# A change to a kernel

A Trainium2 kernel in raw Bass. Each change is traced through the code before it is run; then its result is given, and at the end why.

## The inputs

From the reference program:

~~~python
kernel_name = 'mk_conv_attn_hybrid_d2_conv_nhwc768_r4_b21587'
~~~

The reference program's inputs, by name, type and shape:

~~~text
x: float32 [16, 16, 16, 192]
L0_conv_W1: float32 [48, 192]
L0_conv_b1: float32 [48]
L0_conv_W2: float32 [192, 48]
L0_conv_b2: float32 [192]
L1_attn_Wq: float32 [192, 192]
L1_attn_bq: float32 [192]
L1_attn_Wk: float32 [192, 16]
L1_attn_bk: float32 [16]
L1_attn_Wv: float32 [192, 16]
L1_attn_bv: float32 [16]
L1_ffn_gate_w: float32 [8, 192]
L1_ffn_gate_bank: float32 [8, 192, 384]
L1_ffn_up_bank: float32 [8, 192, 384]
L1_ffn_down_bank: float32 [8, 384, 192]
~~~

## The kernel

This version passes the check below. Parts that the changes do not touch are left out, as marked.

~~~python
from contextlib import ExitStack
import concourse.bass as bass
from concourse import mybir
F32 = mybir.dt.float32
F32R = mybir.dt.float32r
I32 = mybir.dt.int32
U32 = mybir.dt.uint32
ALU = mybir.AluOpType
ACT = mybir.ActivationFunctionType
AX = mybir.AxisListType
P = 128
IMAGES, SIDE, C = 16, 16, 192
SEQ = SIDE * SIDE
TOKENS = IMAGES * SEQ
DH = 48
DP = 64
CB = C - P
HEADS, HD = 12, 16
QW = C + 3 * HD
KC, VC = C, C + 2 * HD
EXPERTS, HID = 8, 384
TILES = TOKENS // P
QT = 4
QUADS = TILES // QT
# ... lines 25 to 31 stand in the diff
EPS = 1e-5
SCALE = HD ** -0.5
def quad(i, s):
    return RING * i + s
def made(n):
    return n + 1 + RING
def freed(n):
    return n + 1
def bcast(ap, axis, n):
    v = ap.unsqueeze(axis)
    shape = list(v.shape)
# ... lines 43 to 52 stand in the diff
            return whole.enter_context(nc.sbuf_tensor(name, shape, dt))
        wa_hi = keep("wa_hi", [P, EXPERTS, 2 * HID], F32R)
        wa_lo = keep("wa_lo", [P, EXPERTS, 2 * HID], F32R)
        wb_hi = keep("wb_hi", [P, EXPERTS, 2 * HID], F32R)
        wb_lo = keep("wb_lo", [CB, EXPERTS, 2 * HID], F32R)
# ... lines 58 to 76 stand in the diff
    def sb(self, name, shape, dt=F32):
        return self.stack.enter_context(self.nc.sbuf_tensor(f"{self.phase}_{name}", shape, dt))
    def ps(self, name, shape):
        return self.stack.enter_context(self.nc.psum_tensor(f"{self.phase}_{name}", shape, F32))
    def sem(self, name):
        return self.stack.enter_context(self.nc.semaphore(f"{self.phase}_{name}"))
def conv_phase(nc, xs, mean, rstd, x_tiles, xT, w1, w2, lowpass, wgu, wa_hi, wa_lo, ytab, eye, ident):
    with ExitStack() as stack:
        a = Scope(nc, stack, "conv")
        w1a, w1b = a.sb("w1a", [P, DH]), a.sb("w1b", [CB + 1, DH])
        w2s = a.sb("w2s", [P, C])
# ... lines 88 to 94 stand in the diff
        stats, mv = a.sb("stats", [P, RING, QT, 6]), a.sb("mv", [P, RING, QT, 2])
        vtmp, half = a.sb("vtmp", [P, RING, QT]), a.sb("half", [P, 1])
        ps_w1, ps_f = a.ps("ps_w1", [P, RING, 512]), a.ps("ps_f", [P, RING, 512])
# ... lines 98 to 104 stand in the diff
        w1_done, fft_done, w2_done = a.sem("w1_done"), a.sem("fft_done"), a.sem("w2_done")
        gelu_done, abs_done, hi_done = a.sem("gelu_done"), a.sem("abs_done"), a.sem("hi_done")
        added, stats_done, mv_done = a.sem("added"), a.sem("stats_done"), a.sem("mv_done")
# ... lines 108 to 110 left out
        with nc.Block() as block:
            @block.sync
            def _(sp):
                sp.dma_start(w1a[:], w1[0:P, :]).then_inc(consts_in, 16)
                sp.dma_start(w1b[:], w1[P:C + 1, :]).then_inc(consts_in, 16)
                def load(i, s):
                    q = quad(i, s)
# ... lines 118 to 125 stand in the diff
                    sp.dma_start(stage[:, s], wgu[0:P, q, :]).then_inc(stage_in[s], 16)
                load(0, 0)
                sp.dma_start(lp[:], lowpass.rearrange("(h p) s -> p h s", p=P)).then_inc(consts_in, 16)
                sp.dma_start(w2s[0:DH + 1, :], w2).then_inc(consts_in, 16)
# ... lines 130 to 137 stand in the diff
                        load(i, s)
                        load_weights(i, s)
            @block.tensor
            def _(pe):
# ... lines 142 to 147 left out
                def in_product(i, s):
                    q = quad(i, s)
                    pe.wait_ge(xt_in[s], 32 * i + 32)
                    pe.wait_ge(gelu_done, freed(q))
                    for t in range(QT):
                        at = ps_w1[:, s, t * DH:(t + 1) * DH]
                        nc.tensor.matmul(at, xta[:, s, bass.ts(t, P)], w1a[:], start=True, stop=False)
                        last = nc.tensor.matmul(at, xtb[:, s, bass.ts(t, P)], w1b[:], start=False, stop=True)
                    last.then_inc(w1_done, 1)
                def lowpass_product(i, s):
                    q = quad(i, s)
                    pe.wait_ge(gelu_done, made(q))
                    pe.wait_ge(abs_done, freed(q))
                    for h in range(2):
                        last = nc.tensor.matmul(ps_f[:, s, 0:SEQ], g[:, s, h].rearrange("p m d -> p (m d)"),
                                                lp[:, h, :], start=(h == 0), stop=(h == 1))
                    last.then_inc(fft_done, 1)
                def out_product(i, s):
                    q = quad(i, s)
                    pe.wait_ge(abs_done, made(q))
                    pe.wait_ge(added, freed(q))
                    for m in range(2):
                        k = slice(DP * m, DP * m + DH + 1)
                        for h in range(2):
                            last = nc.tensor.matmul(ps_c[:, s, m, h * C:(h + 1) * C], yt[k, s, bass.ts(h, P)],
                                                    w2s[k, :], start=True, stop=True)
                    last.then_inc(w2_done, 1)
# ... lines 175 to 184 left out
                last = QUADS // RING - 1
# ... lines 186 to 189 left out
            def _(act):
# ... lines 191 to 195 left out
                def gelu(i, s):
                    q = quad(i, s)
                    act.wait_ge(w1_done, made(q))
                    act.wait_ge(fft_done, freed(q))
# ... lines 200 to 202 left out
                def magnitude(i, s):
                    q = quad(i, s)
                    act.wait_ge(fft_done, made(q))
                    act.wait_ge(w2_done, freed(q))
                    nc.scalar.activation(yt[:, s, :], ps_f[:, s, 0:SEQ], ACT.Abs,
                                         bias=y_bias[:, 0:1]).then_inc(abs_done, 1)
                def split(i, s):
                    act.wait_ge(stage_in[s], 16 * i + 16)
                    nc.scalar.activation(wa_hi[:, quad(i, s), :], stage[:, s], ACT.Copy).then_inc(hi_done, 1)
# ... lines 212 to 222 left out
                last = QUADS // RING - 1
# ... lines 224 to 226 left out
            def _(pool):
# ... lines 228 to 234 left out
                def split(i, s):
# ... lines 236 to 238 left out
                    nc.gpsimd.tensor_tensor(wa_lo[:, q, :], stage[:, s], wa_hi[:, q, :].bitcast(F32),
                                            ALU.subtract).then_inc(lo_done, 1)
# ... lines 241 to 249 left out
                last = QUADS // RING - 1
                split(last, 1)
                deviation(last, 0)
                deviation(last, 1)
            @block.vector
            def _(dve):
                nc.vector.memset(xtb[CB:CB + 1, :, :], 1.0).then_inc(bias_row, 1)
                dve.sem_inc(added, RING)
                dve.sem_inc(stats_done, RING)
# ... lines 259 to 273 stand in the diff
def row_statistics(nc, dve, q, s, xs, stats, mv, written, stats_done, mv_done, pow_done, mean_done, dve_turn):
    dve.wait_ge(written, made(q))
    dve.sem_inc(dve_turn, 1)
    for t in range(QT):
        ins = nc.vector.bn_stats(stats[:, s, t, :], xs[:, QT * q + t, :])
    ins.then_inc(stats_done, 1)
    dve.wait_ge(stats_done, made(q))
    dve.wait_ge(pow_done, freed(q))
    dve.wait_ge(mean_done, freed(q))
# ... lines 283 to 286 left out
def row_deviation(nc, pool, q, s, mv, vtmp, half, mean, rstd, mv_done, eps_done, pow_done, mean_done, pool_turn):
    pool.wait_ge(mv_done, made(q))
    pool.sem_inc(pool_turn, 1)
    nc.gpsimd.tensor_scalar(vtmp[:, s, :], mv[:, s, :, 1], EPS, None, ALU.add).then_inc(eps_done, 1)
    nc.gpsimd.tensor_copy(mean[:, bass.ts(q, QT)], mv[:, s, :, 0]).then_inc(mean_done, 1)
# ... lines 292 to 295 left out
def normalise(nc, dve, q, s, xs, mean, rstd, xn, tr_done, xn_done):
    dve.wait_ge(tr_done, freed(q))
    for t in range(QT):
        at = QT * q + t
        ins = nc.vector.tensor_scalar(xn[:, s, t, :], xs[:, at, :], mean[:, bass.ds(at, 1)],
                                      rstd[:, bass.ds(at, 1)], ALU.subtract, ALU.mult)
    ins.then_inc(xn_done, 1)
def transposes(nc, pe, q, s, xn, eye, ps_a, ps_b, xn_done, ev_done, tr_done):
    pe.wait_ge(xn_done, made(q))
    pe.wait_ge(ev_done, freed(q))
    for t in range(QT):
        nc.tensor.transpose(ps_a[:, s, bass.ts(t, P)], xn[:, s, t, 0:P], eye[:])
        ins = nc.tensor.transpose(ps_b[0:CB, s, bass.ts(t, P)], xn[:, s, t, P:C], eye[:])
    ins.then_inc(tr_done, 1)
def evacuate(nc, act, q, s, ps_a, ps_b, xa, xb, tr_done, used, ev_done):
    act.wait_ge(tr_done, made(q))
# ... lines 312 to 318 stand in the diff
        cos_t, sin_t = a.sb("cos_t", [P, QT, 24]), a.sb("sin_t", [P, QT, 24])
        xn = a.sb("xn", [P, RING, QT, C])
# ... lines 321 to 332 left out
        zero = a.sb("zero", [P, ROW])
        ps_a, ps_b = a.ps("ps_a", [P, RING, 512]), a.ps("ps_b", [P, RING, 512])
        ps_q = a.ps("ps_q", [P, RING, 2, 512])
        consts_in, stored, filled, bias_row = a.sem("consts_in"), a.sem("stored"), a.sem("filled"), a.sem("bias_row")
# ... lines 337 to 342 left out
        pv_done, res_done = a.sem("pv_done"), a.sem("res_done")
# ... lines 344 to 346 left out
        last = QUADS // RING - 1
        with nc.Block() as block:
            @block.sync
            def _(sp):
                sp.dma_start(wqa[:], wqkv[0:P, :]).then_inc(consts_in, 16)
                sp.dma_start(wqb[:], wqkv[P:C + 1, :]).then_inc(consts_in, 16)
                for h in range(2):
# ... lines 354 to 379 stand in the diff
                pe.sem_inc(qkv_done, RING)
                pe.wait_ge(consts_in, 6 * 16)
                pe.wait_ge(bias_row, 1)
                def turn(i, s):
                    transposes(nc, pe, quad(i, s), s, xn, eye, ps_a, ps_b, xn_done, ev_done, tr_done)
                def project(i, s):
                    q = quad(i, s)
                    pe.wait_ge(ev_done, made(q))
                    pe.wait_ge(cp_done, freed(q))
                    for t in range(QT):
                        at = ps_q[:, s, t // 2, (t % 2) * QW:(t % 2 + 1) * QW]
                        nc.tensor.matmul(at, xa[:, s, bass.ts(t, P)], wqa[:], start=True, stop=False)
                        ins = nc.tensor.matmul(at, xb[:, s, bass.ts(t, P)], wqb[:], start=False, stop=True)
# ... lines 393 to 404 stand in the diff
                act.sem_inc(ev_done, RING)
                act.sem_inc(cp_done, RING)
                act.sem_inc(ex_done, RING)
                act.sem_inc(hi_done, RING)
                def out_of_psum(i, s):
                    evacuate(nc, act, quad(i, s), s, ps_a, ps_b, xa, xb, tr_done, qkv_done, ev_done)
                def copy_qkv(i, s):
                    q = quad(i, s)
                    act.wait_ge(qkv_done, made(q))
                    act.wait_ge(prod_done, freed(q))
                    act.wait_ge(pv_done, freed(q))
                    for h in range(2):
                        ins = nc.scalar.activation(qkv[:, s, 2 * h:2 * h + 2, :],
                                                   ps_q[:, s, h, 0:2 * QW].rearrange("p (t c) -> p t c", t=2), ACT.Copy)
                    ins.then_inc(cp_done, 1)
                def exponential(i, s):
                    q = quad(i, s)
                    act.wait_ge(diff_done, made(q))
                    nc.scalar.activation(ex[:, s], diff[:, s], ACT.Exp, scale=SCALE).then_inc(ex_done, 1)
                def split(i, s):
# ... lines 425 to 433 stand in the diff
                with act.Fori(0, last) as i:
                    quad_work(i, 0, True)
                    quad_work(i, 1, True)
                quad_work(last, 0, True)
                quad_work(last, 1, False)
            @block.gpsimd
            def _(pool):
                for c in (lo_done, pow_done, eps_done, mean_done, kk_done, pv_done):
                    pool.sem_inc(c, RING)
                nc.gpsimd.memset(zero[:], 0.0).then_inc(filled, 1)
# ... lines 444 to 446 left out
                def rotate_key(i, s):
                    q = quad(i, s)
                    pool.wait_ge(cp_done, made(q))
                    pool.wait_ge(prod_done, freed(q))
                    pool.sem_inc(pool_turn, 1)
                    nc.gpsimd.tensor_tensor(ka[:], qkv[:, s, :, KC:KC + 24], cos_t[:], ALU.mult)
                    nc.gpsimd.tensor_tensor(kb[:], qkv[:, s, :, KC + 8:KC + 32], sin_t[:], ALU.mult).then_inc(rope_step, 1)
                    pool.wait_ge(rope_step, 3 * q + 1)
                    nc.gpsimd.tensor_tensor(kr[:], ka[:], kb[:], ALU.add).then_inc(rope_step, 1)
                    pool.wait_ge(rope_step, 3 * q + 2)
                    nc.gpsimd.tensor_tensor(kc[:], kr[:, :, 0:HD], cos_t[:, :, 0:HD], ALU.mult)
                    nc.gpsimd.tensor_tensor(kd[:], kr[:, :, 8:8 + HD], sin_t[:, :, 0:HD], ALU.mult).then_inc(rope_step, 1)
                    pool.wait_ge(rope_step, 3 * q + 3)
                    nc.gpsimd.tensor_tensor(kk[:, s], kc[:], kd[:], ALU.subtract).then_inc(kk_done, 1)
                def split(i, s):
# ... lines 462 to 464 left out
                    nc.gpsimd.tensor_tensor(wb_lo[:, q, :], stage[0:CB, s], wb_hi[0:CB, q, :].bitcast(F32),
                                            ALU.subtract).then_inc(lo_done, 1)
                def weigh_value(i, s):
                    q = quad(i, s)
                    pool.wait_ge(wt_done, made(q))
                    pool.wait_ge(res_done, freed(q))
                    pool.sem_inc(pool_turn, 1)
                    w = wt[:, s].rearrange("p (t h) -> p t h", t=QT)
                    for h in range(2):
                        t = slice(2 * h, 2 * h + 2)
                        ins = nc.gpsimd.tensor_tensor(pv[:, s, t], bcast(w[:, t, :], 3, HD),
# ... lines 476 to 495 left out
            def _(dve):
# ... lines 497 to 502 left out
                def scores(i, s):
                    q = quad(i, s)
                    dve.wait_ge(kk_done, made(q))
                    for h in range(2):
                        t = slice(2 * h, 2 * h + 2)
                        ins = nc.vector.tensor_tensor(
# ... lines 509 to 512 left out
                    nc.vector.tensor_reduce(score[:, s], prod[:].rearrange("p t h d -> p (t h) d"), AX.X,
                                            ALU.add).then_inc(score_done, 1)
                    dve.wait_ge(score_done, made(q))
                    nc.vector.tensor_tensor(diff[:, s], score[:, s], score[:, s], ALU.subtract).then_inc(diff_done, 1)
                def weights(i, s):
                    q = quad(i, s)
                    dve.wait_ge(ex_done, made(q))
                    nc.vector.tensor_scalar(den[:, s], ex[:, s], float(HEADS), None, ALU.mult).then_inc(den_done, 1)
# ... lines 521 to 523 left out
                    dve.wait_ge(pv_done, freed(q))
                    nc.vector.tensor_tensor(wt[:, s], den[:, s], rec[:, s], ALU.mult).then_inc(wt_done, 1)
                def residual(i, s):
                    q = quad(i, s)
                    dve.wait_ge(pv_done, made(q))
                    at = xs[:, bass.ts(q, QT), :]
                    nc.vector.tensor_tensor(at, at, pv[:, s].rearrange("p t h d -> p t (h d)"),
                                            ALU.add).then_inc(res_done, 1)
# ... lines 532 to 543 left out
                residual(last, 0)
                weights(last, 1)
                residual(last, 1)
def routing_phase(nc, xs, mean, rstd, eye, gate, tri, iotas, row_tiles, down, wd_hi, wd_lo,
                  idx_map, tile_col, tile_exp):
    E, T = EXPERTS, TILES
    with ExitStack() as stack:
        a = Scope(nc, stack, "route")
        ga, gb = a.sb("ga", [P, E]), a.sb("gb", [CB, E])
        trit = a.sb("trit", [P, P])
        ones = a.sb("ones", [P, P])
        io = a.sb("io", [P, MAPW])
# ... lines 556 to 564 stand in the diff
        lg, pr, tmp, m1, m2, tmp2 = (a.sb(n, [P, T, E]) for n in ("lg", "pr", "tmp", "m1", "m2", "tmp2"))
        both, gates, base = a.sb("both", [P, T, E]), a.sb("gates", [P, T, E]), a.sb("base", [P, T, E])
        tot, inc = a.sb("tot", [P, E, T]), a.sb("inc", [P, E, T])
# ... lines 568 to 579 stand in the diff
        ps_t, ps_m = a.ps("ps_t", [P, 512]), a.ps("ps_m", [P, 512])
        consts_in, gates_out = a.sem("consts_in"), a.sem("gates_out")
# ... lines 582 to 587 left out
        chosen, counted = a.sem("chosen"), a.sem("counted")
        gates_done = a.sem("gates_done")
# ... lines 590 to 596 stand in the diff
                for s in range(RING):
                    sp.sem_inc(rows_out[s], 32)
                for dst, src in consts:
                    sp.dma_start(dst[:], src).then_inc(consts_in, 16)
                def load_weights(i, s):
                    q = quad(i, s)
                    sp.wait_ge(lo_done, freed(q))
                    sp.dma_start(stage[:, s].rearrange("p (k c) -> p k c", k=3),
                                 down[q].rearrange("(k p) c -> p k c", p=P)).then_inc(stage_in[s], 16)
                def store(i, s):
                    q = quad(i, s)
                    sp.wait_ge(xn_done, made(q))
                    sp.dma_start(row_tiles[:, bass.ts(q, QT), 0:C], xn[:, s]).then_inc(rows_out[s], 16)
                    sp.dma_start(row_tiles[:, bass.ts(q, QT), C:GC], xn[:, s, :, P:C]).then_inc(rows_out[s], 16)
# ... lines 611 to 616 left out
                for s in range(RING):
                    sp.wait_ge(rows_out[s], 32 * (QUADS // RING + 1))
                sp.wait_ge(gates_out, 16)
            @block.gpsimd
            def _(pool):
                pool.sem_inc(lo_done, RING)
                nc.gpsimd.memset(ones[:], 1.0).then_inc(filled, 1)
                def split(i, s):
# ... lines 625 to 627 left out
                    nc.gpsimd.tensor_tensor(wd_lo[:, q, :], stage[:, s], wd_hi[:, q, :].bitcast(F32),
                                            ALU.subtract).then_inc(lo_done, 1)
# ... lines 630 to 633 left out
            def _(act):
                act.sem_inc(ev_done, RING)
                act.sem_inc(hi_done, RING)
                with act.Fori(0, QUADS // RING) as i:
                    for s in range(RING):
# ... lines 639 to 641 left out
                        nc.scalar.activation(wd_hi[:, q, :], stage[:, s], ACT.Copy).then_inc(hi_done, 1)
# ... lines 643 to 645 left out
            def _(pe):
# ... lines 647 to 651 left out
                def gate_product(i, s):
                    q = quad(i, s)
                    pe.wait_ge(ev_done, made(q))
                    for t in range(QT):
                        at = ps_g[:, bass.ds((QT * q + t) * E, E)]
# ... lines 657 to 672 left out
                nc.tensor.matmul(ps_t[:, 0:T * E], ones[:], flat, start=True, stop=True).then_inc(counted, 1)
# ... lines 674 to 685 left out
            def _(dve):
# ... lines 687 to 694 left out
                def then(ins):
                    ins.then_inc(chain, 1)
                    count[0] += 1
                    dve.wait_ge(chain, count[0])
                tt2, ts = nc.vector.tensor_tensor, nc.vector.tensor_scalar
                def reduce(dst, src, op):
                    then(nc.vector.tensor_reduce(dst, src, AX.X, op))
# ... lines 702 to 704 left out
                dve.wait_ge(gate_done, QUADS + RING)
# ... lines 706 to 708 left out
                tt2(lg[:], logits, over(mx), ALU.subtract).then_inc(diff_done, 1)
# ... lines 710 to 725 left out
                tt2(both[:], m1[:], m2[:], ALU.add).then_inc(chosen, 1)
# ... lines 727 to 733 left out
                tt2(gates[:], tmp[:], tmp2[:], ALU.add).then_inc(gates_done, 1)
# ... lines 735 to 739 left out
                then(tt2(tot[:], inc[:], tot[:], ALU.subtract))
                then(tt2(base[:], ps_p[:, 0:T * E].rearrange("p (t e) -> p t e", e=E), off[:], ALU.add))
                then(tt2(base[:], base[:], tot[:].rearrange("p e t -> p t e"), ALU.add))
                tt2(tmp[:], m1[:], base[:], ALU.mult)
                then(tt2(tmp2[:], m2[:], base[:], ALU.mult))
                nc.vector.tensor_reduce(pos[:, 0, :], tmp[:], AX.X, ALU.add)
                reduce(pos[:, 1, :], tmp2[:], ALU.add)
                then(nc.vector.tensor_copy(posi[:], pos[:]))
                ts(keyi[:, 0], posi[:], 7, None, ALU.arith_shift_right)
                then(ts(keyi[:, 1], posi[:], P - 1, None, ALU.bitwise_and))
                then(nc.vector.tensor_copy(keyb[:], keyi[:]))
                def hot(n, t, k, ring):
# ... lines 752 to 758 stand in the diff
                with dve.Fori(1, T) as t:
# ... lines 760 to 767 stand in the diff
                then(tt2(gc[:], ge[:], bcast(ce[:], 1, TILES_MAX), ALU.mult))
                e_j, start_j, a_j, b_j, c_j, d_j, v_j, w_j = (tt[:, k, :] for k in range(8))
                nc.vector.tensor_reduce(e_j, ge[:], AX.X, ALU.add)
                reduce(start_j, gc[:], ALU.add)
                ts(v_j, e_j, float(E), None, ALU.is_lt)
# ... lines 773 to 802 stand in the diff
        silu_done, hid_done = a.sem("silu_done"), a.sem("hid_done")
        h_hi_done, h_lo_done, y_done = a.sem("h_hi_done"), a.sem("h_lo_done"), a.sem("y_done")
        N = TILES_MAX
        with nc.Block() as block:
            @block.gpsimd
            def _(pool):
# ... lines 809 to 849 stand in the diff
                    pe.sem_inc(c, RING)
                def expert(i, r):
                    return pe.value_load(tile_exp[0:1, bass.ds(XR * i + r, 1)], min_val=0, max_val=EXPERTS - 1)
                def turn_x(i, r):
                    j, n, slot = XR * i + r, i + r // XR, r % XR
                    pe.wait_ge(gathered[slot], 16 * n + 16)
                    pe.wait_ge(x_lob_done, j + RING)
                    nc.tensor.transpose(ps_x[:, 0:P], xt[:, slot, 0:P], eye[:])
                    nc.tensor.transpose(ps_x[:, P:2 * P], xt[:, slot, P:GC], eye[:]).then_inc(xt_done, 1)
                def product(i, r, e, dst, col, read, done):
# ... lines 860 to 862 left out
                    pe.wait_ge(read, freed(j))
                    at = dst[:, s, 0:HID]
# ... lines 865 to 870 left out
                    nc.tensor.matmul(at, hb[0:CB, :], wb_lo[:, e, w], start=False, stop=True).then_inc(done, 1)
# ... lines 872 to 878 left out
                def down_product(i, r, e):
                    j, s = XR * i + r, r % RING
                    pe.wait_ge(h_lo_done, made(j))
                    pe.wait_ge(y_done, freed(j))
                    at = ps_y[:, s, 0:C]
# ... lines 884 to 894 left out
                def step(i, r, more=True):
# ... lines 896 to 916 left out
            def _(act):
                for c in (x_hi_done, silu_done, h_hi_done, y_done):
                    act.sem_inc(c, RING)
                def x_high(i, r):
                    j, s = XR * i + r, r % RING
                    act.wait_ge(xt_done, made(j))
                    act.wait_ge(up_done, freed(j))
                    nc.scalar.activation(x_hi[:, s, :], ps_x[:, 0:2 * P], ACT.Copy).then_inc(x_hi_done, 1)
                def silu(i, r):
                    j, s = XR * i + r, r % RING
                    act.wait_ge(gate_done, made(j))
                    act.wait_ge(hid_done, freed(j))
                    nc.scalar.activation(sg[:, s, :], ps_g[:, s, 0:HID], ACT.Silu).then_inc(silu_done, 1)
                def h_high(i, r):
                    j, s = XR * i + r, r % RING
                    act.wait_ge(ht_done, made(j))
                    act.wait_ge(y_mm, freed(j))
                    nc.scalar.activation(h_hi[:, s, :], ps_h[:, 0:HID], ACT.Copy).then_inc(h_hi_done, 1)
                def weigh(i, r):
# ... lines 936 to 943 stand in the diff
                for r in range(1, XR + 1):
# ... lines 945 to 959 stand in the diff
                    h_high(n, r - 1)
                    if r + 1 < XR:
# ... lines 962 to 968 stand in the diff
                for c in (x_lo_done, x_lob_done, hid_done, h_lo_done):
                    dve.sem_inc(c, RING)
                def x_low(i, r):
                    j, s = XR * i + r, r % RING
                    dve.wait_ge(x_hi_done, made(j))
                    dve.wait_ge(up_done, freed(j))
                    nc.vector.tensor_tensor(x_lo[:, s, :], ps_x[:, 0:P], x_hi[:, s, 0:P].bitcast(F32),
                                            ALU.subtract).then_inc(x_lo_done, 1)
                    b = x_hi[CB:P, s, P:2 * P]
                    nc.vector.tensor_tensor(b, ps_x[CB:P, P:2 * P], b.bitcast(F32), ALU.subtract).then_inc(x_lob_done, 1)
                def hidden(i, r):
# ... lines 980 to 982 left out
                    dve.wait_ge(ht_done, freed(j))
                    nc.vector.tensor_tensor(hid[:, s, :], ps_u[:, s, 0:HID], sg[:, s, :], ALU.mult).then_inc(hid_done, 1)
                def h_low(i, r):
                    j, s = XR * i + r, r % RING
                    dve.wait_ge(h_hi_done, made(j))
                    dve.wait_ge(y_mm, freed(j))
                    nc.vector.tensor_tensor(h_lo[:, s, :], ps_h[:, 0:HID], h_hi[:, s, :].bitcast(F32),
                                            ALU.subtract).then_inc(h_lo_done, 1)
# ... lines 991 to 993 left out
                with dve.Fori(0, N // XR - 1) as i:
# ... lines 995 to 998 left out
                n = N // XR - 1
                for r in range(1, XR):
                    h_low(n, r - 1)
                    if r + 1 < XR:
# ... lines 1003 to 1013 stand in the diff
    from concourse import mybir as mb
    from concourse.bass_utils import run_bass_kernel_spmd as run
    f = np.float32
    get = {k: np.asarray(v) for k, v in inputs.items()}
    x = get["x"].reshape(TOKENS, C)
    line = int((SIDE * SIDE * 0.25) ** 0.5 // 2)
    mask = np.zeros((SIDE, SIDE))
    mask[SIDE // 2 - line:SIDE // 2 + line, SIDE // 2 - line:SIDE // 2 + line] = 1.0
    unit = np.eye(SEQ).reshape(SEQ, SIDE, SIDE)
    spec = np.fft.fftshift(np.fft.fft2(unit, norm="forward"), axes=(-2, -1)) * mask
    low = np.fft.ifft2(np.fft.ifftshift(spec, axes=(-2, -1)), norm="forward").real.reshape(SEQ, SEQ)
    inv = (1.0 / 10000.0 ** (np.arange(0, HD, 2, dtype=f) / f(HD))).astype(f)
    ang = np.arange(SEQ, dtype=f)[:, None] * inv[None, :]
# ... lines 1027 to 1040 stand in the diff
    rows = lambda *v: np.ascontiguousarray(np.concatenate(v, 0))
    wk, bk = get["L1_attn_Wk"], get["L1_attn_bk"]
    wqkv = rows(np.concatenate([get["L1_attn_Wq"], wk, wk, get["L1_attn_Wv"]], 1),
                np.concatenate([get["L1_attn_bq"], bk, bk, get["L1_attn_bv"]])[None, :])
    arrays = {
        "x": np.ascontiguousarray(x),
        "xT": np.ascontiguousarray(x.T),
        "w1": rows(get["L0_conv_W1"].T, get["L0_conv_b1"][None, :]),
        "w2": rows(get["L0_conv_W2"].T, get["L0_conv_b2"][None, :]),
        "lowpass": low.astype(f),
        "wqkv": wqkv,
        "cos": np.concatenate([cos, cos, cos], 1),
# ... lines 1053 to 1069 left out
~~~

## The check

Each version is built for the chip and then run in the instruction-level simulator with its race detector on. The run must end, and the outputs must be finite and agree with the reference within bounds. A version can fail by a data race, a semaphore race, a deadlock, NaN or inf, wrong values, a read of memory that it has not written, or a refusal by the build. The simulator fills memory that was never written with NaN and refuses most reads of bytes that still belong to an earlier tile. The race detector takes semaphore waits and drains, with what follows from them, as order. Queue order serves between TensorE's matmuls and transposes, except in the row-tile case below; on another engine it does not order a compute instruction's write after an earlier compute instruction's read, whatever the distance. It also counts as data races, when nothing orders them, two engines on one PSUM bank and 32-partition quadrant, reads included; two matmuls from different row tiles of one tiling mode into one bank and quadrant; and two Pool instructions in which different Q7 cores both read or both write the same 16 partitions, the cores being counted from each operand's start partition. A wait on an engine's compute instruction covers its earlier compute instructions. Most reads of SBUF or PSUM bytes last written under another tensor's name are refused, padding included.

## Change 1, to the kernel above

~~~diff
--- before.py
+++ after.py
@@ -25,7 +25,8 @@
 RING = 2
 SLOTS = 32
 MAPW = EXPERTS * SLOTS
-XR = 4
+YR = 3
+XR = 6
 TILES_MAX = -(-(2 * TOKENS // P + EXPERTS - 1) // XR) * XR
 GC = C + CB
 ROW = GC + 8
@@ -43,10 +44,9 @@
     shape[axis] = n
     return v.broadcast_to(shape)
 def program(nc, x, xT, w1, w2, lowpass, wqkv, cos, sin, gate, wgu, down, tri, ident, iotas, ytab, out):
-    acc = nc.dram_tensor("acc", [TOKENS + P, C], F32)
+    chosen_rows = nc.dram_tensor("chosen_rows", [2 * TOKENS + (EXPERTS + 2) * P, C], F32)
     rows = nc.dram_tensor("rows", [TOKENS + P, ROW], F32)
     x_tiles = x.rearrange("(t p) c -> p t c", p=P)
-    acc_tiles = acc[0:TOKENS, :].rearrange("(t p) c -> p t c", p=P)
     row_tiles = rows[0:TOKENS, :].rearrange("(t p) c -> p t c", p=P)
     with ExitStack() as whole:
         def keep(name, shape, dt=F32):
@@ -58,19 +58,16 @@
         wd_hi = keep("wd_hi", [P, EXPERTS, 3 * C], F32R)
         wd_lo = keep("wd_lo", [P, EXPERTS, 3 * C], F32R)
         eye = keep("eye", [P, P])
-        idx_map = keep("idx_map", [P, MAPW + 1], I32)
+        idx_map = keep("idx_map", [P, MAPW + 2, 2], I32)
         tile_col = keep("tile_col", [P, TILES_MAX], I32)
         tile_exp = keep("tile_exp", [P, TILES_MAX], I32)
-        tokens_scope = ExitStack()
-        xs = tokens_scope.enter_context(nc.sbuf_tensor("xs", [P, TILES, C], F32))
-        mean = tokens_scope.enter_context(nc.sbuf_tensor("mean", [P, TILES], F32))
-        rstd = tokens_scope.enter_context(nc.sbuf_tensor("rstd", [P, TILES], F32))
+        xs = keep("xs", [P, TILES, C])
+        mean, rstd = keep("mean", [P, TILES]), keep("rstd", [P, TILES])
         conv_phase(nc, xs, mean, rstd, x_tiles, xT, w1, w2, lowpass, wgu, wa_hi, wa_lo, ytab, eye, ident)
-        attention_phase(nc, xs, mean, rstd, eye, wqkv, cos, sin, acc_tiles, acc, rows, wgu, wb_hi, wb_lo)
+        attention_phase(nc, xs, mean, rstd, eye, wqkv, cos, sin, rows, wgu, wb_hi, wb_lo)
         routing_phase(nc, xs, mean, rstd, eye, gate, tri, iotas, row_tiles, down, wd_hi, wd_lo,
                       idx_map, tile_col, tile_exp)
-        tokens_scope.close()
-        expert_phase(nc, eye, rows, acc, out, wa_hi, wa_lo, wb_hi, wb_lo, wd_hi, wd_lo, idx_map, tile_col, tile_exp)
+        expert_phase(nc, xs, eye, rows, chosen_rows, out, wa_hi, wa_lo, wb_hi, wb_lo, wd_hi, wd_lo, idx_map, tile_col, tile_exp)
 class Scope:
     def __init__(self, nc, stack, phase):
         self.nc, self.stack, self.phase = nc, stack, phase
@@ -88,7 +85,6 @@
         lp = a.sb("lp", [P, 2, SEQ])
         y_bias = a.sb("y_bias", [P, 1])
         xta, xtb = a.sb("xta", [P, RING, QT * P]), a.sb("xtb", [CB + 1, RING, QT * P])
-        xin = a.sb("xin", [P, RING, QT, C])
         g = a.sb("g", [P, RING, 2, 2, DP])
         yt = a.sb("yt", [P, RING, SEQ])
         stage = a.sb("stage", [P, RING, 2 * HID])
@@ -98,7 +94,7 @@
         ps_c = a.ps("ps_c", [P, RING, 2, 512])
         consts_in = a.sem("consts_in")
         xt_in = [a.sem(f"xt_in{s}") for s in range(RING)]
-        x_in = [a.sem(f"x_in{s}") for s in range(RING)]
+        x_in = [a.sem(f"x_in{s}") for s in range(4)]
         stage_in = [a.sem(f"stage_in{s}") for s in range(RING)]
         filled = a.sem("filled")
         bias_row = a.sem("bias_row")
@@ -118,8 +114,6 @@
                     sp.wait_ge(w1_done, freed(q))
                     sp.dma_start(xta[:, s, :], xT[0:P, bass.ts(q, QT * P)]).then_inc(xt_in[s], 16)
                     sp.dma_start(xtb[0:CB, s, :], xT[P:C, bass.ts(q, QT * P)]).then_inc(xt_in[s], 16)
-                    sp.wait_ge(added, freed(q))
-                    sp.dma_start(xin[:, s], x_tiles[:, bass.ts(q, QT), :]).then_inc(x_in[s], 16)
                 def load_weights(i, s):
                     q = quad(i, s)
                     sp.wait_ge(lo_done, freed(q))
@@ -130,8 +124,11 @@
                 sp.dma_start(w2s[DP:DP + DH + 1, :], w2).then_inc(consts_in, 16)
                 sp.dma_start(y_bias[:], ytab).then_inc(consts_in, 16)
                 sp.dma_start(eye[:], ident).then_inc(consts_in, 16)
+                load(0, 1)
+                for k, x_part in enumerate(x_in):
+                    part = slice(k * TILES // 4, (k + 1) * TILES // 4)
+                    sp.dma_start(xs[:, part, :], x_tiles[:, part, :]).then_inc(x_part, 16)
                 load_weights(0, 0)
-                load(0, 1)
                 load_weights(0, 1)
                 with sp.Fori(1, QUADS // RING) as i:
                     for s in range(RING):
@@ -259,15 +256,15 @@
                 dve.sem_inc(mv_done, RING)
                 def finish(i, s):
                     q = quad(i, s)
-                    dve.wait_ge(x_in[s], 16 * i + 16)
                     dve.wait_ge(w2_done, made(q))
                     for m in range(2):
+                        at = xs[:, bass.ts(2 * q + m, 2), :]
                         ins = nc.vector.tensor_tensor(
-                            xs[:, bass.ts(2 * q + m, 2), :],
-                            ps_c[:, s, m, 0:2 * C].rearrange("p (h c) -> p h c", h=2),
-                            xin[:, s, 2 * m:2 * m + 2, :], ALU.add)
+                            at, ps_c[:, s, m, 0:2 * C].rearrange("p (h c) -> p h c", h=2), at, ALU.add)
                     ins.then_inc(added, 1)
                     row_statistics(nc, dve, q, s, xs, stats, mv, added, stats_done, mv_done, pow_done, mean_done, dve_turn)
+                for x_part in x_in:
+                    dve.wait_ge(x_part, 16)
                 with dve.Fori(0, QUADS // RING) as i:
                     for s in range(RING):
                         finish(i, s)
@@ -312,7 +309,7 @@
     act.wait_ge(used, freed(q))
     nc.scalar.activation(xa[:, s, :], ps_a[:, s, :], ACT.Copy)
     nc.scalar.activation(xb[0:CB, s, :], ps_b[0:CB, s, :], ACT.Copy).then_inc(ev_done, 1)
-def attention_phase(nc, xs, mean, rstd, eye, wqkv, cos, sin, acc_tiles, acc, rows, wgu, wb_hi, wb_lo):
+def attention_phase(nc, xs, mean, rstd, eye, wqkv, cos, sin, rows, wgu, wb_hi, wb_lo):
     with ExitStack() as stack:
         a = Scope(nc, stack, "attn")
         wqa, wqb = a.sb("wqa", [P, QW]), a.sb("wqb", [CB + 1, QW])
@@ -354,26 +351,18 @@
                     sp.dma_start(cos_t[:, 2 * h:2 * h + 2, :], cos.rearrange("(h p) d -> p h d", p=P)).then_inc(consts_in, 16)
                     sp.dma_start(sin_t[:, 2 * h:2 * h + 2, :], sin.rearrange("(h p) d -> p h d", p=P)).then_inc(consts_in, 16)
                 sp.wait_ge(filled, 2)
-                sp.dma_start(acc[TOKENS:TOKENS + P, :], zero[:, 0:C]).then_inc(stored, 16)
                 sp.dma_start(rows[TOKENS:TOKENS + P, :], zero[:]).then_inc(stored, 16)
                 def load_weights(i, s):
                     q = quad(i, s)
                     sp.wait_ge(lo_done, freed(q))
                     sp.dma_start(stage[0:CB, s], wgu[P:C, q, :]).then_inc(stage_in[s], 16)
                     sp.dma_start(stage[CB:P, s], wgu[P:C, q, :]).then_inc(stage_in[s], 16)
-                def store(i, s):
-                    q = quad(i, s)
-                    sp.wait_ge(res_done, made(q))
-                    sp.dma_start(acc_tiles[:, bass.ts(q, QT), :], xs[:, bass.ts(q, QT), :]).then_inc(stored, 16)
                 load_weights(0, 0)
                 load_weights(0, 1)
                 with sp.Fori(1, QUADS // RING) as i:
                     for s in range(RING):
                         load_weights(i, s)
-                        store(i - 1, s)
-                store(last, 0)
-                store(last, 1)
-                sp.wait_ge(stored, 16 * (QUADS + 2))
+                sp.wait_ge(stored, 16)
             @block.tensor
             def _(pe):
                 pe.sem_inc(tr_done, RING)
@@ -393,12 +382,12 @@
                     ins.then_inc(qkv_done, 1)
                 turn(0, 0)
                 with pe.Fori(0, last) as i:
+                    project(i, 0)
                     turn(i, 1)
-                    project(i, 0)
+                    project(i, 1)
                     turn(i + 1, 0)
-                    project(i, 1)
+                project(last, 0)
                 turn(last, 1)
-                project(last, 0)
                 project(last, 1)
             @block.scalar
             def _(act):
@@ -425,9 +414,9 @@
                     act.wait_ge(stage_in[s], 32 * i + 32)
                     nc.scalar.activation(wb_hi[:, quad(i, s), :], stage[:, s], ACT.Copy).then_inc(hi_done, 1)
                 def quad_work(i, s, more):
+                    copy_qkv(i, s)
                     if more:
                         out_of_psum(i + (s + 1) // RING, (s + 1) % RING)
-                    copy_qkv(i, s)
                     split(i, s)
                     exponential(i, s)
                 out_of_psum(0, 0)
@@ -556,9 +545,10 @@
         desc = a.sb("desc", [P, T, E])
         off = a.sb("off", [P, T, E])
         first = a.sb("first", [P, E, T])
-        idp = a.sb("idp", [P, T])
+        idp = a.sb("idp", [P, 2, T])
         step = a.sb("step", [P, SLOTS])
-        pad = a.sb("pad", [P, 2])
+        pad = a.sb("pad", [P, 5])
+        last_col = a.sb("last_col", [P, TILES_MAX])
         xn = a.sb("xn", [P, RING, QT, C])
         xa, xb = a.sb("xa", [P, RING, QT * P]), a.sb("xb", [CB, RING, QT * P])
         stage = a.sb("stage", [P, RING, 3 * C])
@@ -568,12 +558,12 @@
         red = a.sb("red", [P, 12, T])
         pos, keyb = a.sb("pos", [P, 2, T]), a.sb("keyb", [P, 2, 2, T])
         posi, keyi = a.sb("posi", [P, 2, T], I32), a.sb("keyi", [P, 2, 2, T], I32)
-        cnt = a.sb("cnt", [P, E, SLOTS])
         ce, cum = a.sb("ce", [P, E]), a.sb("cum", [P, E])
         ge, gc = a.sb("ge", [P, TILES_MAX, E]), a.sb("gc", [P, TILES_MAX, E])
         tt = a.sb("tt", [P, 8, TILES_MAX])
         hot_b = a.sb("hot_b", [P, RING, P], F32R)
         hot_a = a.sb("hot_a", [P, RING, MAPW], F32R)
+        cnt = m1[:].rearrange("p t e -> p (t e)").rearrange("p (e k) -> p e k", e=E)
         slot_v, slot_t = base[:].rearrange("p t e -> p (t e)"), both[:].rearrange("p t e -> p (t e)")
         ps_a, ps_b = a.ps("ps_a", [P, RING, 512]), a.ps("ps_b", [P, RING, 512])
         ps_g, ps_p = a.ps("ps_g", [P, 512]), a.ps("ps_p", [P, 512])
@@ -590,7 +580,7 @@
         hot_done, map_done = a.sem("hot_done"), a.sem("map_done")
         last = QUADS // RING - 1
         consts = [(ga, gate[0:P, :]), (gb, gate[P:C, :]), (trit, tri)] + [
-            (dst, src) for dst, src in zip((io, desc, off, first, idp, step, pad), iotas)]
+            (dst, src) for dst, src in zip((io, desc, off, first, idp, step, pad, last_col), iotas)]
         with nc.Block() as block:
             @block.sync
             def _(sp):
@@ -752,7 +742,7 @@
                     if n is not None:
                         dve.wait_ge(map_done, n - 1)
                     ts(hot_b[:, ring, :], io[:, 0:P], keyb[:, 1, k, bass.ds(t, 1)], None, ALU.is_equal)
-                    ts(hot_a[:, ring, :], io[:], keyb[:, 0, k, bass.ds(t, 1)], idp[:, bass.ds(t, 1)],
+                    ts(hot_a[:, ring, :], io[:], keyb[:, 0, k, bass.ds(t, 1)], idp[:, k, bass.ds(t, 1)],
                        ALU.is_equal, ALU.mult).then_inc(hot_done, 1)
                 hot(None, 0, 0, 0)
                 hot(None, 0, 1, 1)
@@ -760,8 +750,8 @@
                     hot(2 * t, t, 0, 0)
                     hot(2 * t + 1, t, 1, 1)
                 tot_e = inc[:, :, T - 1]
-                then(tt2(cnt[:], bcast(tot_e, 2, SLOTS), bcast(step[:], 1, E), ALU.is_gt))
-                reduce(ce[:], cnt[:], ALU.add)
+                then(tt2(cnt, bcast(tot_e, 2, SLOTS), bcast(step[:], 1, E), ALU.is_gt))
+                reduce(ce[:], cnt, ALU.add)
                 then(nc.vector.tensor_tensor_scan(cum[:], ones[:, 0:E], ce[:], 0.0, ALU.mult, ALU.add))
                 J = io[:, 0:TILES_MAX]
                 then(tt2(ge[:], bcast(J, 2, E), bcast(cum[:], 1, TILES_MAX), ALU.is_ge))
@@ -773,30 +763,45 @@
                 then(tt2(a_j, J, start_j, ALU.subtract))
                 then(nc.vector.scalar_tensor_tensor(out=b_j, in0=e_j, scalar=float(SLOTS), in1=a_j,
                                                     op0=ALU.mult, op1=ALU.add))
-                then(ts(c_j, b_j, -float(MAPW), None, ALU.add))
+                then(tt2(c_j, b_j, last_col[:], ALU.subtract))
                 then(tt2(d_j, c_j, v_j, ALU.mult))
-                ts(tile_col[:], d_j, float(MAPW), None, ALU.add)
+                tt2(tile_col[:], d_j, last_col[:], ALU.add)
                 ts(tile_exp[:], e_j, float(E - 1), None, ALU.min)
+                flat_t = "p t e -> p (t e)"
+                slot_i, slot_e = tmp[:].bitcast(I32).rearrange(flat_t), desc[:].rearrange(flat_t)
+                then(nc.vector.tensor_copy(slot_i, io[:]))
+                then(ts(slot_i, slot_i, MAPW - SLOTS, 2, ALU.bitwise_and, ALU.arith_shift_left))
+                then(nc.vector.tensor_copy(slot_e, slot_i))
                 dve.wait_ge(map_done, 2 * T)
                 then(nc.vector.tensor_copy(slot_v, ps_m[:, 0:MAPW]))
-                then(ts(slot_t, slot_v, 0.0, pad[:, 0:1], ALU.is_equal, ALU.mult))
-                nc.vector.scalar_tensor_tensor(out=idx_map[:, 0:MAPW], in0=slot_v, scalar=-1.0, in1=slot_t,
-                                               op0=ALU.add, op1=ALU.add)
-                nc.vector.tensor_copy(idx_map[:, MAPW:MAPW + 1], pad[:, 1:2])
-def expert_phase(nc, eye, rows, acc, out, wa_hi, wa_lo, wb_hi, wb_lo, wd_hi, wd_lo, idx_map, tile_col, tile_exp):
+                ts(slot_t, slot_v, 0.0, pad[:, 0:1], ALU.is_equal, ALU.mult)
+                size = tmp2[:].rearrange(flat_t)
+                stt = nc.vector.scalar_tensor_tensor
+                then(stt(out=size, in0=slot_v, scalar=-1.0, in1=slot_v, op0=ALU.mult, op1=ALU.max))
+                then(stt(out=slot_t, in0=size, scalar=-1.0, in1=slot_t, op0=ALU.add, op1=ALU.add))
+                then(stt(out=slot_e, in0=slot_v, scalar=0.0, in1=slot_e, op0=ALU.is_equal, op1=ALU.mult))
+                then(stt(out=slot_e, in0=slot_t, scalar=0.0, in1=slot_e, op0=ALU.add, op1=ALU.add))
+                then(ts(slot_v, slot_v, 0.0, float(TOKENS), ALU.is_le, ALU.mult))
+                nc.vector.tensor_copy(idx_map[:, 0:MAPW, 0], slot_t)
+                tt2(idx_map[:, 0:MAPW, 1], slot_e, slot_v, ALU.add)
+                nc.vector.tensor_copy(idx_map[:, MAPW:MAPW + 2, :], pad[:, 1:5].rearrange("p (a b) -> p a b", a=2))
+def expert_phase(nc, xs, eye, rows, chosen_rows, out, wa_hi, wa_lo, wb_hi, wb_lo, wd_hi, wd_lo, idx_map, tile_col, tile_exp):
     with ExitStack() as stack:
         a = Scope(nc, stack, "moe")
         xt = a.sb("xt", [P, XR, ROW])
-        idx = a.sb("idx", [P, XR], I32)
+        idx = a.sb("idx", [P, XR, 2], I32)
         x_hi = a.sb("x_hi", [P, RING, 2 * P], F32R)
         x_lo = a.sb("x_lo", [P, RING, P], F32R)
         sg, hid = a.sb("sg", [P, RING, HID]), a.sb("hid", [P, RING, HID])
         h_hi, h_lo = a.sb("h_hi", [P, RING, HID], F32R), a.sb("h_lo", [P, RING, HID], F32R)
-        y = a.sb("y", [P, RING, C])
+        y = a.sb("y", [P, YR, C])
+        pick = a.sb("pick", [P, RING, 2, QT, C])
         ps_x, ps_h = a.ps("ps_x", [P, 512]), a.ps("ps_h", [P, 512])
         ps_g, ps_u, ps_y = (a.ps(n, [P, RING, 512]) for n in ("ps_gt", "ps_u", "ps_y"))
         gathered = [a.sem(f"gathered{s}") for s in range(XR)]
-        scattered, copied = a.sem("scattered"), a.sem("copied")
+        scattered = [a.sem(f"scattered{s}") for s in range(YR)]
+        picked, out_stored = ([a.sem(f"{n}{s}") for s in range(RING)] for n in ("picked", "out_stored"))
+        sum_done, total_done = a.sem("sum_done"), a.sem("total_done")
         idx_done, pool_turn = a.sem("idx_done"), a.sem("pool_turn")
         xt_done, gate_done, up_done, ht_done, y_mm = (a.sem(n) for n in ("xt_done", "gate_done", "up_done", "ht_done", "y_mm"))
         x_hi_done, x_lo_done, x_lob_done = a.sem("x_hi_done"), a.sem("x_lo_done"), a.sem("x_lob_done")
@@ -809,41 +814,42 @@
                 pool.sem_inc(idx_done, RING)
                 def gather(i, r):
                     j, n, slot = XR * i + r, i + r // XR, r % XR
-                    col = pool.value_load(tile_col[0:1, bass.ds(j, 1)], min_val=0, max_val=MAPW)
-                    nc.gpsimd.tensor_copy(idx[:, slot:slot + 1], idx_map[:, bass.ds(col, 1)]).then_inc(idx_done, 1)
+                    col = pool.value_load(tile_col[0:1, bass.ds(j, 1)], min_val=0, max_val=MAPW + 1)
+                    nc.gpsimd.tensor_copy(idx[:, slot, :], idx_map[:, bass.ds(col, 1), :]).then_inc(idx_done, 1)
                     pool.wait_ge(idx_done, made(j))
                     pool.sem_inc(pool_turn, 1)
                     nc.gpsimd.indirect_dma_start(
                         xt[:, slot, :], None, rows.ap(),
-                        bass.IndirectOffsetOnAxis(ap=idx[:, slot:slot + 1], axis=0)).then_inc(gathered[slot], 16)
+                        bass.IndirectOffsetOnAxis(ap=idx[:, slot, 0:1], axis=0)).then_inc(gathered[slot], 16)
                 def scatter(i, r):
                     j, slot = XR * i + r, r % XR
                     pool.wait_ge(y_done, made(j))
                     pool.sem_inc(pool_turn, 1)
                     nc.gpsimd.indirect_dma_start(
-                        acc.ap(), bass.IndirectOffsetOnAxis(ap=idx[:, slot:slot + 1], axis=0),
-                        y[:, slot % RING, :], None, compute_op=ALU.add).then_inc(scattered, 16)
+                        chosen_rows.ap(), bass.IndirectOffsetOnAxis(ap=idx[:, slot, 1:2], axis=0),
+                        y[:, slot % YR, :], None).then_inc(scattered[slot % YR], 16)
                 def landed(i, r):
-                    pool.wait_ge(scattered, 16 * (XR * i + r) + 16)
+                    pool.wait_ge(scattered[r % YR], 16 * (XR // YR * i + r // YR) + 16)
                     pool.sem_inc(pool_turn, 1)
-                for r in range(XR):
+                for r in range(XR - 1):
                     gather(0, r)
                 scatter(0, 0)
+                gather(0, XR - 1)
                 for r in range(1, XR):
+                    scatter(0, r)
                     landed(0, r - 1)
                     gather(0, r + XR - 1)
-                    scatter(0, r)
                 with pool.Fori(1, N // XR - 1) as i:
                     for r in range(XR):
+                        scatter(i, r)
                         landed(i, r - 1)
                         gather(i, r + XR - 1)
-                        scatter(i, r)
                 n = N // XR - 1
                 for r in range(XR):
+                    scatter(n, r)
                     landed(n, r - 1)
                     if r == 0:
                         gather(n, XR - 1)
-                    scatter(n, r)
             @block.tensor
             def _(pe):
                 for c in (xt_done, gate_done, up_done, ht_done, y_mm):
@@ -936,8 +942,10 @@
                     j, slot, s = XR * i + r, r % XR, r % RING
                     e = act.value_load(tile_exp[0:1, bass.ds(j, 1)], min_val=0, max_val=EXPERTS - 1)
                     act.wait_ge(y_mm, made(j))
-                    nc.scalar.activation(y[:, s, :], ps_y[:, s, 0:C], ACT.Copy,
+                    nc.scalar.activation(y[:, r % YR, :], ps_y[:, s, 0:C], ACT.Copy,
                                          scale=xt[:, slot, bass.ds(GC + e, 1)]).then_inc(y_done, 1)
+                def y_free(i, r):
+                    act.wait_ge(scattered[r % YR], 16 * (XR // YR * i + r // YR))
                 x_high(0, 0)
                 x_high(0, 1)
                 silu(0, 0)
@@ -945,15 +953,15 @@
                     h_high(0, r - 1)
                     x_high(0, r + 1)
                     silu(0, r)
-                    if r >= 3:
-                        act.wait_ge(scattered, 16 * (r - 2))
+                    if r > YR:
+                        y_free(0, r - 1)
                     weigh(0, r - 1)
                 with act.Fori(1, N // XR - 1) as i:
                     for r in range(1, XR + 1):
                         h_high(i, r - 1)
                         x_high(i, r + 1)
                         silu(i, r)
-                        act.wait_ge(scattered, 16 * (XR * i + r - 2))
+                        y_free(i, r - 1)
                         weigh(i, r - 1)
                 n = N // XR - 1
                 for r in range(1, XR + 1):
@@ -962,7 +970,7 @@
                         x_high(n, r + 1)
                     if r < XR:
                         silu(n, r)
-                    act.wait_ge(scattered, 16 * (XR * n + r - 2))
+                    y_free(n, r - 1)
                     weigh(n, r - 1)
             @block.vector
             def _(dve):
@@ -1003,11 +1011,39 @@
                         x_low(n, r + 1)
                     hidden(n, r)
                 h_low(n, XR - 1)
+                with dve.Fori(0, QUADS // RING) as i:
+                    for s in range(RING):
+                        q = quad(i, s)
+                        dve.wait_ge(picked[s], 32 * i + 32)
+                        nc.vector.tensor_tensor(pick[:, s, 0], pick[:, s, 0], pick[:, s, 1],
+                                                ALU.add).then_inc(sum_done, 1)
+                        dve.wait_ge(sum_done, q + 1)
+                        at = xs[:, bass.ts(q, QT), :]
+                        nc.vector.tensor_tensor(at, at, pick[:, s, 0], ALU.add).then_inc(total_done, 1)
             @block.sync
             def _(sp):
-                sp.wait_ge(scattered, 16 * N)
-                sp.dma_start(out, acc[0:TOKENS, :]).then_inc(copied, 16)
-                sp.wait_ge(copied, 16)
+                out_tiles = out.rearrange("(t p) c -> p t c", p=P)
+                picks = chosen_rows[0:2 * TOKENS, :].rearrange("(k t p) c -> k p t c", k=2, p=P)
+                for r in range(YR):
+                    sp.wait_ge(scattered[r], 16 * N // YR)
+                def load(i, s):
+                    q = quad(i, s)
+                    for k in range(2):
+                        sp.dma_start(pick[:, s, k], picks[k, :, bass.ts(q, QT), :]).then_inc(picked[s], 16)
+                def store(i, s):
+                    q = quad(i, s)
+                    sp.wait_ge(total_done, q + 1)
+                    sp.dma_start(out_tiles[:, bass.ts(q, QT), :], xs[:, bass.ts(q, QT), :]).then_inc(out_stored[s], 16)
+                load(0, 0)
+                load(0, 1)
+                with sp.Fori(1, QUADS // RING) as i:
+                    for s in range(RING):
+                        store(i - 1, s)
+                        load(i, s)
+                for s in range(RING):
+                    store(QUADS // RING - 1, s)
+                for s in range(RING):
+                    sp.wait_ge(out_stored[s], 16 * QUADS // RING)
 def kernel(**inputs):
     import numpy as np
     import concourse.bacc as bacc
@@ -1027,14 +1063,17 @@
     cos, sin = np.cos(ang).astype(f), np.sin(ang).astype(f)
     rep = lambda v: np.ascontiguousarray(np.broadcast_to(v.astype(f).reshape(1, -1), (P, v.size)))
     p = np.arange(P)
+    token = (p[:, None] + P * np.arange(TILES)[None, :] + 1).astype(f)
     iotas = [
         rep(np.arange(MAPW)),
         rep(np.tile(EXPERTS - np.arange(EXPERTS), TILES)),
         rep(np.tile(TOKENS * np.arange(EXPERTS), TILES)),
         rep(np.tile((np.arange(TILES) > 0), EXPERTS)),
-        (p[:, None] + P * np.arange(TILES)[None, :] + 1).astype(f),
+        np.stack([token, -token], 1),
         rep(P * np.arange(SLOTS)),
-        np.stack([TOKENS + 1 + p, TOKENS + p], 1).astype(f),
+        np.stack([TOKENS + 1 + p, TOKENS + p, 2 * TOKENS + P * EXPERTS + p,
+                  TOKENS + p, 2 * TOKENS + P * (EXPERTS + 1) + p], 1).astype(f),
+        rep(MAPW + np.arange(TILES_MAX) % 2),
     ]
     ytab = np.zeros((P, 1), f)
     ytab[[DH, DP + DH]] = 1.0
~~~

### Trace

1. Hunks in order.
 - Constants: YR=3, XR 4→6.
 - DRAM: `acc` gives way to `chosen_rows` [9472, 192].
 - Persistent SBUF: `idx_map` [P,258,2]; `xs`, `mean`, `rstd` stay for the expert phase.
 - Conv: `xin` dropped, four `x_in` semaphores, x loaded into `xs`, addition in place.
 - Attention: the acc stores go; PE and ACT reordered.
 - Routing: signed `idp`, `pad` [P,5], `last_col`, `cnt` over `m1`, new map arithmetic.
 - Expert: XR=6 gather slots, three `y` slots, per-slot `scattered`, plain scatter, pick-and-sum tail.
 - Host: iotas.

2. Tile count. 2*4096/128+7 = 71, rounded up to 72 by 6. So N=72, N//XR=12, XR//YR=2. XR is even and a multiple of 3, so `r % RING` and `r % YR` agree with j%2 and j%3.

3. Space, in bytes per partition at 32-byte rounding.
 - Persistent: wa/wb 4*24576=98304; wd 2*18432=36864; eye 512; idx_map 2064→2080; tile_col and tile_exp 576; xs 24576; mean and rstd 256. Total 163168.
 - Routing: ga, gb, trit, ones, io 2112; desc, off, first 3072; idp 256; step 128; pad 32; last_col 288; xn 6144; xa, xb 8192; stage 4608; six [T,E] 6144; three more 3072; tot, inc 2048; red 1536; pos, keyb, posi, keyi 1536; ce, cum 64; ge, gc 4608; tt 2304; hot_b 1024; hot_a 2048. Total 49216.
 - Sum 212384. The Trainium skill's SBUF page gives about 208 KiB usable; about 212,800 leaves about 400. The old total is 211968. Keeping `cnt` separate would have made 213408, so the alias is what fits it.
 - Expert: xt 6336, idx 48→64, x_hi/x_lo 3072, sg/hid/h 12288, y 2304, pick 12288 = 36352. Sum 199520. Fits.
 - Conv loses 12288 and gains 1024. Attention gains 1024; its total cannot be formed because allocations are left out.

4. Conv. `sp.dma_start(xs[:, part, :], x_tiles[:, part, :])` covers tiles 0-7, 8-15, 16-23, 24-31, one semaphore each. `dve.wait_ge(x_part, 16)` on all four precedes the loop. `at` at quad 0, m=1 is tiles 2,3; at quad 7, m=1 it is tiles 30,31, the tiles `xin` used to supply. One input is PSUM and the other SBUF, which is legal. The removed `added` wait guarded only `xin`; `xta` keeps `w1_done`. `load(0, 1)` waits `w1_done` for freed(1)=2, the initial credit. Statistics still wait for `added`.

5. Attention order. PE: turn(0), project(0), turn(1), project(1), turn(2). ACT: ev(0), copy(0), ev(1), split, exp(0), copy(1). Can copy before evacuation form a cycle? project(q) needs ev(q) and copy(q-2); copy(q) needs project(q), product(q-2), pv(q-2); turn(q+1) needs xn(q+1) and ev(q-1). For q=0 the needs on q-2 and q-1 are credits. A normalisation needs the transpose two quads back, which needs a project three back. Every edge goes backwards. DVE's own loop is left out, but copy(q) now needs less from DVE than before, since it no longer stands behind ev(q+1). At the end PE does project(last,0), turn(last,1), project(last,1); ACT matches. `ps_q` is guarded by `cp_done`, `xa` by `qkv_done` passed as `used`, `ps_a` by `ev_done`: each explicit, none borrowed from the old order.

6. Attention sync. One DMA increments `stored`, and the wait is 16. `zero` is filled before (`filled`, 2). No reader of `acc` remains.

7. Constants in routing. Eleven DMAs now increment `consts_in`; the waits are left out, so whether they count `len(consts)` cannot be seen.

8. Alias `cnt`. `m1` is last read by `tt2(tmp[:], m1[:], base[:], ...)`, followed by many `then` waits on DVE. Its name stays m1, and 256 elements split as 8×32. `tmp` and `tmp2` likewise have their last printed readers before later chain waits; no such reader of `desc` is printed.

9. Map arithmetic, each dependent pair closed by `then`. `slot_i` = column & 224, shifted left 2 = 128e; at column 255 it is 896. `slot_v` is token+1, -(token+1) or 0.
 - v=5: size 5, slot_t 4, slot_e 4, slot_v 0: rows 4 and 4.
 - v=-5: slot_t 4, second index 4+4096=4100.
 - v=0: slot_t = -1+4097+p = 4096+p; slot_e = that+128e; plus 4096 because `is_le` holds: 8192+128e+p.
 The unwaited `ts(slot_t, ...)` is covered by the next instruction's wait. Values are below 2^24, so the fp32 ALU is exact. The sign in `hot_a` costs no mantissa. AND and shift act on an int32 view, as `keyi`'s operations do.

10. Pads. An invalid tile has v_j=0, so tile_col = 256 + j%2 ≤ 257, within `max_val=MAPW + 1` and 258 columns. The largest row is 8192+1152+127=9471, within 9472.

11. Is `tensor_copy(idx[:, slot, :], idx_map[:, bass.ds(col, 1), :])` legal, [P,2] from [P,1,2]? The element counts agree. Printed constants such as `desc` [P,T,E] are loaded from two-dimensional host arrays, so at least DMA may take unequal ranks, though argument building is left out. A residual build risk.

12. Gather and scatter. Prologue: gather 0-4, scatter 0, gather 5; then scatter 1, landed 0, gather 6 into slot 0. Middle, i=1, r=0: scatter 6, landed(1,-1) waits scattered[2] ≥ 16*(2-1)+16=32, met by scatters 2 and 5; gather 11 then takes slot 5. Last: i=10, r=5 gathers 70; n=11, r=0 gathers 71. Slot j-1 is rewritten after scatter j-1 landed, which follows y_done, the transposes and the scale read.

13. Two scatters are in flight. Can they hit one row? Real slots give distinct rows in 0..8191. Empty slots of an expert occur only in its last tile, with its own 128-row pad. Invalid tiles j and j+1 differ by parity; j+2 is issued after landed(j) at step j+1. No overlap. Scatter j and j+3 share a semaphore, but j has landed before j+3 is issued, so the DMA page's warning about shared increments is met.

14. `y`. weigh(j) writes y[j%3]. y_free(i,r) waits 16*(2i+r//3): j=3 →16, j=6 →32, j=71 →16*(22+1)=368, scatters 2..68 being 23. Right. Before scatter j, gathers through j+4 are issued, while ACT needs j+2 ahead; no cycle.

15. Tail. Sync waits 16*72//3=384 on each semaphore, all 24 scatters. Every token has two picks, so rows 0..8191 are written. DVE waits 32i+32, the full count of both loads; `sum_done` orders the read-after-write. A reload of `pick` follows `total_done`; the store reads `xs` after it. The final wait is 64, four stores per slot. The result is xs+p0+p1, as acc held.

16. The riskiest access is the overlapping scatter into `chosen_rows`, closed by distinct indices plus `landed(i, r - 1)`. Residual doubts are a detector taking an indirect write as the whole tensor, the unseen `consts_in` counts, operand rank, and about 400 bytes of slack. No printed fault stands; the forecast is a pass.

Verdict before the run: it passes the check (chance of passing: 76 in 100).

### Result

The version passed the check.

## Why change 1 passed

A near version failed with a data race:

~~~text
RaceCondition: Single-core race (core 0)
WRITE(chosen_rows) without proper synchronization with prior op WRITE(chosen_rows) that updates moe_scattered2 to 368, but this WRITE only waited on moe_scattered2 >= 352. Both are SDMA packets (numbered per (queue, engine) ring, over the whole run, in the order their producers registered them): prior is packet #140 on SWDGE queue 0 (qPoolDynamic) engine 8; current is packet #141 on SWDGE queue 0 (qPoolDynamic) engine 8: same ring (engine 8), but no packet from #140 up to (not including) #141 carries DMB or WB, and a bit on the later packet itself orders nothing before it. Remedy: DMB or WB on [cut]
[cut]
~~~

From that version to this one:

~~~diff
--- before.py
+++ after.py
@@ -45,5 +45,5 @@
     return v.broadcast_to(shape)
 def program(nc, x, xT, w1, w2, lowpass, wqkv, cos, sin, gate, wgu, down, tri, ident, iotas, ytab, out):
-    chosen_rows = nc.dram_tensor("chosen_rows", [2 * TOKENS + P, C], F32)
+    chosen_rows = nc.dram_tensor("chosen_rows", [2 * TOKENS + (EXPERTS + 2) * P, C], F32)
     rows = nc.dram_tensor("rows", [TOKENS + P, ROW], F32)
     x_tiles = x.rearrange("(t p) c -> p t c", p=P)
@@ -59,5 +59,5 @@
         wd_lo = keep("wd_lo", [P, EXPERTS, 3 * C], F32R)
         eye = keep("eye", [P, P])
-        idx_map = keep("idx_map", [P, MAPW + 1, 2], I32)
+        idx_map = keep("idx_map", [P, MAPW + 2, 2], I32)
         tile_col = keep("tile_col", [P, TILES_MAX], I32)
         tile_exp = keep("tile_exp", [P, TILES_MAX], I32)
@@ -548,5 +548,6 @@
         idp = a.sb("idp", [P, 2, T])
         step = a.sb("step", [P, SLOTS])
-        pad = a.sb("pad", [P, 3])
+        pad = a.sb("pad", [P, 5])
+        last_col = a.sb("last_col", [P, TILES_MAX])
         xn = a.sb("xn", [P, RING, QT, C])
         xa, xb = a.sb("xa", [P, RING, QT * P]), a.sb("xb", [CB, RING, QT * P])
@@ -580,5 +581,5 @@
         last = QUADS // RING - 1
         consts = [(ga, gate[0:P, :]), (gb, gate[P:C, :]), (trit, tri)] + [
-            (dst, src) for dst, src in zip((io, desc, off, first, idp, step, pad), iotas)]
+            (dst, src) for dst, src in zip((io, desc, off, first, idp, step, pad, last_col), iotas)]
         with nc.Block() as block:
             @block.sync
@@ -763,19 +764,26 @@
                 then(nc.vector.scalar_tensor_tensor(out=b_j, in0=e_j, scalar=float(SLOTS), in1=a_j,
                                                     op0=ALU.mult, op1=ALU.add))
-                then(ts(c_j, b_j, -float(MAPW), None, ALU.add))
+                then(tt2(c_j, b_j, last_col[:], ALU.subtract))
                 then(tt2(d_j, c_j, v_j, ALU.mult))
-                ts(tile_col[:], d_j, float(MAPW), None, ALU.add)
+                tt2(tile_col[:], d_j, last_col[:], ALU.add)
                 ts(tile_exp[:], e_j, float(E - 1), None, ALU.min)
+                flat_t = "p t e -> p (t e)"
+                slot_i, slot_e = tmp[:].bitcast(I32).rearrange(flat_t), desc[:].rearrange(flat_t)
+                then(nc.vector.tensor_copy(slot_i, io[:]))
+                then(ts(slot_i, slot_i, MAPW - SLOTS, 2, ALU.bitwise_and, ALU.arith_shift_left))
+                then(nc.vector.tensor_copy(slot_e, slot_i))
                 dve.wait_ge(map_done, 2 * T)
                 then(nc.vector.tensor_copy(slot_v, ps_m[:, 0:MAPW]))
                 ts(slot_t, slot_v, 0.0, pad[:, 0:1], ALU.is_equal, ALU.mult)
-                size = tmp2[:].rearrange("p t e -> p (t e)")
+                size = tmp2[:].rearrange(flat_t)
                 stt = nc.vector.scalar_tensor_tensor
                 then(stt(out=size, in0=slot_v, scalar=-1.0, in1=slot_v, op0=ALU.mult, op1=ALU.max))
                 then(stt(out=slot_t, in0=size, scalar=-1.0, in1=slot_t, op0=ALU.add, op1=ALU.add))
+                then(stt(out=slot_e, in0=slot_v, scalar=0.0, in1=slot_e, op0=ALU.is_equal, op1=ALU.mult))
+                then(stt(out=slot_e, in0=slot_t, scalar=0.0, in1=slot_e, op0=ALU.add, op1=ALU.add))
                 then(ts(slot_v, slot_v, 0.0, float(TOKENS), ALU.is_le, ALU.mult))
                 nc.vector.tensor_copy(idx_map[:, 0:MAPW, 0], slot_t)
-                tt2(idx_map[:, 0:MAPW, 1], slot_t, slot_v, ALU.add)
-                nc.vector.tensor_copy(idx_map[:, MAPW, :], pad[:, 1:3])
+                tt2(idx_map[:, 0:MAPW, 1], slot_e, slot_v, ALU.add)
+                nc.vector.tensor_copy(idx_map[:, MAPW:MAPW + 2, :], pad[:, 1:5].rearrange("p (a b) -> p a b", a=2))
 def expert_phase(nc, xs, eye, rows, chosen_rows, out, wa_hi, wa_lo, wb_hi, wb_lo, wd_hi, wd_lo, idx_map, tile_col, tile_exp):
     with ExitStack() as stack:
@@ -807,5 +815,5 @@
                 def gather(i, r):
                     j, n, slot = XR * i + r, i + r // XR, r % XR
-                    col = pool.value_load(tile_col[0:1, bass.ds(j, 1)], min_val=0, max_val=MAPW)
+                    col = pool.value_load(tile_col[0:1, bass.ds(j, 1)], min_val=0, max_val=MAPW + 1)
                     nc.gpsimd.tensor_copy(idx[:, slot, :], idx_map[:, bass.ds(col, 1), :]).then_inc(idx_done, 1)
                     pool.wait_ge(idx_done, made(j))
@@ -840,6 +848,6 @@
                 for r in range(XR):
                     scatter(n, r)
+                    landed(n, r - 1)
                     if r == 0:
-                        landed(n, r - 1)
                         gather(n, XR - 1)
             @block.tensor
@@ -1064,5 +1072,7 @@
         np.stack([token, -token], 1),
         rep(P * np.arange(SLOTS)),
-        np.stack([TOKENS + 1 + p, TOKENS + p, 2 * TOKENS + p], 1).astype(f),
+        np.stack([TOKENS + 1 + p, TOKENS + p, 2 * TOKENS + P * EXPERTS + p,
+                  TOKENS + p, 2 * TOKENS + P * (EXPERTS + 1) + p], 1).astype(f),
+        rep(MAPW + np.arange(TILES_MAX) % 2),
     ]
     ytab = np.zeros((P, 1), f)
~~~

The riskiest access is the unaccumulated scatter into `chosen_rows` with two in flight: `scatter(j)` is issued when only scatter j-2 is known to have landed.

Two things keep it right. Padding rows differ between neighbours: an expert's empty slots go to `8192 + 128*e + p`, and invalid tiles alternate between columns 256 and 257 (rows from 9216 and from 9344). Tiles two apart are ordered by `landed`, now also called at every `r` of the last trip.

The near version sent all padding to `2 * TOKENS + p` and, in the last trip, called `landed` only at r == 0. Its value is 16*22 = 352 on `scattered[2]`, so scatter 65 had landed. The increment to 368 is the 23rd, scatter 68. Scatters 69 and 70 had no wait for it; 71 did, through ACT's `y_free`. The message names no tile numbers; 68 against 69 is likely, since the packets are adjacent in one ring.

Here 69 still may overlap 68, so separate rows decide that pair, and the added `landed` decides 68 against 70. The rule comes from the message and from the Trainium skill's DMA page: one ring or queue does not order two DMAs' writes; the completion semaphore does.

The trace in hindsight. The forecast was right. Step 13 decided it, pairing distinct padding rows for neighbours with `landed` for tiles two apart; steps 9, 10 and 12 supplied the rows and waits. One figure in step 3 is false: conv loses 6144 bytes, not 12288, because `xin` is [P, 2, 4, 192] in fp32, the shape that the same step counts as 6144 for `xn`. The fit does not turn on it, since conv still shrinks on balance. Recounting gives the same 212384 bytes for routing, row limit 9471, and waits 32, 368 and 384. Steps 7 and 8 rested partly on left-out lines (the `consts_in` waits, last readers of aliased buffers), step 5 on DVE's unseen loop, and step 11 on a guess about operand rank. The pass settles those for the check, along with the space margin and the doubt about whole-tensor tracking of indirect writes. None of this was run on a chip.

To carry over. When an accumulating scatter becomes a plain one with several in flight, check the padding rows of every pair that may overlap, including the trailing invalid tiles, and check that the last trip keeps the waits of the steady loop.
